# Typed attention layer: new tile lags and part order on the tensor, vector, scalar and sync engines

A Trainium2 kernel in raw Bass, reviewed for correctness before it was run.

## The reference

~~~python
import numpy as np
import jax
import jax.numpy as jnp
def _softmax(x, axis=-1):
    return jax.nn.softmax(x, axis=axis)
def _gelu(x):
    return jax.nn.gelu(x, approximate=True)
def _silu(x):
    return jax.nn.silu(x)
def _sigmoid(x):
    return jax.nn.sigmoid(x)
def _layernorm(x, axis=-1, eps=1e-05):
    m = jnp.mean(x, axis=axis, keepdims=True)
    v = jnp.var(x, axis=axis, keepdims=True)
    return (x - m) / jnp.sqrt(v + eps)
def _scatter_add(tgt, idx, src, axis=0):
    return tgt.at[idx].add(src)
def _segment_sum(src, seg, n):
    return jax.ops.segment_sum(src, seg, n)
kernel_name = 'mk_gnn_resnorm_d2_gnn_r8_15b642'
def setup_inputs(seed: int=0):
    np.random.seed(seed)
    _w = jnp.asarray
    def _rec_inputs():
        import jax
        import jax.numpy as jnp
        _gk = jax.random.key(seed)
        x = -0.0003713 + 1 * jax.random.normal(jax.random.fold_in(_gk, 1), (12500, 256), jnp.float32)
        src = jax.random.randint(jax.random.fold_in(_gk, 2), (200000,), 0, 12500, jnp.int32)
        dst = jax.random.randint(jax.random.fold_in(_gk, 3), (200000,), 0, 12500, jnp.int32)
        _o = jnp.argsort(dst, stable=True)
        src = src[_o]
        dst = dst[_o]
        edge_type_64 = jax.random.randint(jax.random.fold_in(_gk, 12), (200000,), 0, 64, jnp.int32)
        return (x, src, dst, edge_type_64)
    x, src, dst, edge_type_64 = _rec_inputs()
    def _L0_gnn_setup():
        import jax, jax.numpy as jnp
        import numpy as np
        N_NODES = 6250
        N_EDGES = 62500
        IN_DIM = 256
        HID = 64
        HEADS = 4
        N_REL = 64
        key = jax.random.key(seed)
        ks = jax.random.split(key, 16)
        s = 0.02
        return {'node_features': jax.random.normal(ks[0], (N_NODES, IN_DIM), jnp.float32), 'edge_index': jax.random.randint(ks[1], (2, N_EDGES), 0, N_NODES, jnp.int32), 'edge_relations': jax.random.randint(ks[2], (N_EDGES,), 0, N_REL, jnp.int32), 'query_emb': jax.random.normal(ks[3], (IN_DIM,), jnp.float32), 'Wq': jax.random.normal(ks[4], (IN_DIM, HID * HEADS), jnp.float32) * s, 'bq': jnp.zeros((HID * HEADS,), jnp.float32), 'Wk': jax.random.normal(ks[5], (IN_DIM, HID * HEADS), jnp.float32) * s, 'bk': jnp.zeros((HID * HEADS,), jnp.float32), 'Wv': jax.random.normal(ks[6], (IN_DIM, HID * HEADS), jnp.float32) * s, 'bv': jnp.zeros((HID * HEADS,), jnp.float32), 'rel_w': jax.random.normal(ks[7], (N_REL, HID), jnp.float32) * s, 'Wo': jax.random.normal(ks[8], (HID * HEADS, IN_DIM), jnp.float32) * s, 'bo': jnp.zeros((IN_DIM,), jnp.float32), 'gamma': jnp.ones((IN_DIM,), jnp.float32), 'beta': jnp.zeros((IN_DIM,), jnp.float32)}
    _L0_gnn_all = _L0_gnn_setup()
    _L0_gnn_in = {k: v for k, v in _L0_gnn_all.items() if k in ('query_emb', 'Wq', 'bq', 'Wk', 'bk', 'Wv', 'bv', 'rel_w', 'Wo', 'bo', 'gamma', 'beta')}
    del _L0_gnn_all
    def _L1_gnn_setup():
        import jax, jax.numpy as jnp
        import numpy as np
        N = 12500
        E = 200000
        IN = 256
        H = 4
        C = 64
        key = jax.random.key(seed)
        k1, k2, k3, k4, k5, k6 = jax.random.split(key, 6)
        x = jax.random.normal(k1, (N, IN), dtype=jnp.float32)
        edge_index = jax.random.randint(k2, (2, E), 0, N, dtype=jnp.int64)
        W = jax.random.normal(k3, (IN, H * C), dtype=jnp.float32) * (1.0 / np.sqrt(IN))
        att_src = jax.random.normal(k4, (H, C), dtype=jnp.float32) * 0.1
        att_dst = jax.random.normal(k5, (H, C), dtype=jnp.float32) * 0.1
        bias = jax.random.normal(k6, (H * C,), dtype=jnp.float32) * 0.01
        return {'x': x, 'edge_index': edge_index, 'W': W, 'att_src': att_src, 'att_dst': att_dst, 'bias': bias}
    _L1_gnn_all = _L1_gnn_setup()
    _L1_gnn_in = {k: v for k, v in _L1_gnn_all.items() if k in ('W', 'att_src', 'att_dst', 'bias')}
    del _L1_gnn_all
    return {'x': x, 'src': src, 'dst': dst, 'edge_type_64': edge_type_64, 'L0_gnn_query_emb': _L0_gnn_in['query_emb'], 'L0_gnn_Wq': _L0_gnn_in['Wq'], 'L0_gnn_bq': _L0_gnn_in['bq'], 'L0_gnn_Wk': _L0_gnn_in['Wk'], 'L0_gnn_bk': _L0_gnn_in['bk'], 'L0_gnn_Wv': _L0_gnn_in['Wv'], 'L0_gnn_bv': _L0_gnn_in['bv'], 'L0_gnn_rel_w': _L0_gnn_in['rel_w'], 'L0_gnn_Wo': _L0_gnn_in['Wo'], 'L0_gnn_bo': _L0_gnn_in['bo'], 'L0_gnn_gamma': _L0_gnn_in['gamma'], 'L0_gnn_beta': _L0_gnn_in['beta'], 'L1_gnn_W': _L1_gnn_in['W'], 'L1_gnn_att_src': _L1_gnn_in['att_src'], 'L1_gnn_att_dst': _L1_gnn_in['att_dst'], 'L1_gnn_bias': _L1_gnn_in['bias']}
def reference(x, src, dst, edge_type_64, L0_gnn_query_emb, L0_gnn_Wq, L0_gnn_bq, L0_gnn_Wk, L0_gnn_bk, L0_gnn_Wv, L0_gnn_bv, L0_gnn_rel_w, L0_gnn_Wo, L0_gnn_bo, L0_gnn_gamma, L0_gnn_beta, L1_gnn_W, L1_gnn_att_src, L1_gnn_att_dst, L1_gnn_bias):
    import jax
    import jax.numpy as jnp
    def _L0_gnn_ref(node_features, edge_index, edge_relations, query_emb, Wq, bq, Wk, bk, Wv, bv, rel_w, Wo, bo, gamma, beta):
        import jax, jax.numpy as jnp
        import numpy as np
        N_NODES = 6250
        N_EDGES = 62500
        IN_DIM = 256
        HID = 64
        HEADS = 4
        N_REL = 64
        N = node_features.shape[0]
        D = rel_w.shape[1]
        H = Wq.shape[1] // D
        enh = node_features + 0.1 * query_emb[None, :]
        Q = (enh @ Wq + bq).reshape(N, H, D)
        K = (enh @ Wk + bk).reshape(N, H, D)
        V = (enh @ Wv + bv).reshape(N, H, D)
        src, dst = (edge_index[0], edge_index[1])
        rel = rel_w[edge_relations]
        mod_k = K[src] + 0.2 * rel[:, None, :]
        scores = jnp.einsum('ehd,ehd->eh', Q[dst], mod_k) / D ** 0.5
        seg_max = jax.ops.segment_max(scores, dst, num_segments=N)
        ex = jnp.exp(scores - seg_max[dst])
        denom = jax.ops.segment_sum(ex, dst, num_segments=N)
        w = ex / denom[dst]
        agg = jax.ops.segment_sum(w[:, :, None] * V[src], dst, num_segments=N)
        deg = jax.ops.segment_sum(jnp.ones((src.shape[0],), jnp.float32), dst, num_segments=N)
        msgs = jnp.where(deg[:, None, None] > 0, agg, V)
        out = msgs.reshape(N, H * D) @ Wo + bo
        x = out + node_features
        mu = jnp.mean(x, axis=-1, keepdims=True)
        var = jnp.var(x, axis=-1, keepdims=True)
        return (x - mu) / jnp.sqrt(var + 1e-05) * gamma + beta
    def _L1_gnn_ref(x, edge_index, W, att_src, att_dst, bias):
        import jax, jax.numpy as jnp
        import numpy as np
        N = 12500
        E = 200000
        IN = 256
        H = 4
        C = 64
        n = x.shape[0]
        loops = jnp.arange(n, dtype=edge_index.dtype)
        src = jnp.concatenate([edge_index[0], loops])
        dst = jnp.concatenate([edge_index[1], loops])
        xp = (x @ W).reshape(n, H, C)
        a_src = jnp.einsum('nhc,hc->nh', xp, att_src)
        a_dst = jnp.einsum('nhc,hc->nh', xp, att_dst)
        alpha = jax.nn.leaky_relu(a_src[src] + a_dst[dst], negative_slope=0.2)
        amax = jax.ops.segment_max(alpha, dst, num_segments=n)
        amax = jnp.where(jnp.isfinite(amax), amax, 0.0)
        ex = jnp.exp(alpha - amax[dst])
        denom = jax.ops.segment_sum(ex, dst, num_segments=n)
        w = ex / denom[dst]
        msg = xp[src] * w[..., None]
        agg = jax.ops.segment_sum(msg, dst, num_segments=n)
        out = agg.reshape(n, H * C) + bias
        return jax.nn.elu(out)
    edge_index = jnp.stack([src, dst])
    x = _layernorm(x + _L0_gnn_ref(x, edge_index, edge_type_64, L0_gnn_query_emb, L0_gnn_Wq, L0_gnn_bq, L0_gnn_Wk, L0_gnn_bk, L0_gnn_Wv, L0_gnn_bv, L0_gnn_rel_w, L0_gnn_Wo, L0_gnn_bo, L0_gnn_gamma, L0_gnn_beta), axis=-1)
    x = _layernorm(x + _L1_gnn_ref(x, edge_index, L1_gnn_W, L1_gnn_att_src, L1_gnn_att_dst, L1_gnn_bias), axis=-1)
    return x
_drawn_inputs = setup_inputs
def setup_inputs(seed=0):
    import zlib
    import numpy as np
    out = dict(_drawn_inputs(seed))
    spreads = {'L0_gnn_bq': (0.0, 0.8),
     'L0_gnn_bk': (0.0, 2.0),
     'L0_gnn_bv': (0.0, 0.398),
     'L0_gnn_bo': (0.0, 0.1),
     'L0_gnn_gamma': (1.0, 0.2),
     'L0_gnn_beta': (0.0, 0.1)}
    factors = {'L0_gnn_query_emb': 8.0,
     'L0_gnn_Wq': 8.0,
     'L0_gnn_Wk': 8.0,
     'L0_gnn_Wv': 3.798,
     'L0_gnn_rel_w': 64.0,
     'L1_gnn_bias': 6.145}
    for name, (base, spread) in spreads.items():
        noise = np.random.default_rng([zlib.crc32(name.encode()), seed]).standard_normal(out[name].shape)
        drawn = base * np.exp(spread * noise) if base else spread * noise
        out[name] = jnp.asarray(drawn.astype(out[name].dtype))
    for name, factor in factors.items():
        out[name] = (out[name] * factor).astype(out[name].dtype)
    return out
~~~

## The kernel before

This version passed the check below.

Parts that the change does not touch are left out, as marked.

~~~python
from contextlib import ExitStack
import numpy as np
import concourse.bass as bass
from concourse import mybir
F32 = mybir.dt.float32
BF16 = mybir.dt.bfloat16
I32 = mybir.dt.int32
U8 = mybir.dt.uint8
ALU = mybir.AluOpType
ACT = mybir.ActivationFunctionType
AX = mybir.AxisListType.X
P = 128
N = 12500
E = 200000
D = 256
HEADS = 4
HC = 64
REL = 64
ROWS = -(-N // P)
NP = ROWS * P
BLOCKS = 4
AHEAD = 4
BIG = float(2.0 ** 100)
NOEDGE = -float(2.0 ** 90)
PAD_DST = 1 << 20
TN = 32
TPB = P // TN
CH = 3
MAIN = CH * P
SPILL = 32
SLOTS = MAIN + SPILL
TILES = -(-E // MAIN)
PER = 5
TROWS = -(-TILES // PER)
SPAN = PER * MAIN
PERIOD = 16
GROUP = 3
GAP = 4
POS = 20
SETTLE = 8
V = HC + 1
VW = HEADS * V
KV = D + VW
C1 = D + 2 * HEADS
V1 = VW + P + HEADS
AG = HC + 2
CALLS = TPB * CH
EARLY = 3
G_TILES = NP // TN
G_PAIRS = G_TILES // 2
G_CH = 4
G_MAIN = G_CH * P
G_LEFT = P
G_SLOTS = G_MAIN + G_LEFT
G_GT = G_TILES // TPB
G_PASSES = -(-E // G_MAIN)
G_UNROLL = 8
G_V1 = D + P
SAMPLE = 512
NS = -(-max(E + G_SLOTS, TROWS * SPAN + MAIN) // SAMPLE)
EP = NS * SAMPLE
C_ID = 0
C_NEG1 = C_ID + P
C_LATER = C_NEG1 + P
C_KEY1 = C_LATER + 1
C_COVER = C_KEY1 + 2
C_THIN = C_COVER + PER
C_TYPE = C_THIN + PER
C_CODE = C_TYPE + 1
C_FAST = C_CODE + 1
C_DIAG = C_FAST
C_THR = C_DIAG + TN
C_CMP = C_THR + TPB
C_NEG = C_CMP + 2
C_TAU = C_NEG + P
C_GRP = C_TAU + TPB
C_SLOT = C_GRP + TPB
C_PASS = C_SLOT + G_LEFT
C_CMP1 = C_PASS + G_PASSES
C_N = C_CMP1 + 2
FAR = float(2.0 ** 50)
# ... lines 82 to 165 left out
class Stage:
# ... lines 167 to 176 left out
    def sb(self, name, shape, dt=F32):
        return self.ctx.enter_context(self.nc.sbuf_tensor(f"{self.tag}_{name}", shape, dt))
    def ps(self, name, shape):
        return self.ctx.enter_context(self.nc.psum_tensor(f"{self.tag}_{name}", shape, F32))
    def sem(self, name):
        self.held.append(self.nc.alloc_semaphore(f"{self.tag}_{name}"))
# ... lines 183 to 197 left out
class BlockPart:
# ... lines 199 to 202 left out
    def at(self, t):
# ... lines 204 to 211 left out
        elif 0 <= b.n < self.count:
            self.fn(b)
def interleave(eng, first, *parts):
    assert (TILES - first) % PERIOD == 0
    def step(t):
# ... lines 217 to 227 left out
def first_nodes(k, eng, t, places):
    if t.slot(TPB) == 0:
        eng.load(places, k.first_row[:, bass.ds(t.n, TPB)])
    return eng.snap(places[t.slot(TPB)], min_val=0, max_val=N)
def sums_settled(eng, b, result_out, seen):
# ... lines 233 to 241 left out
ROOT_MAGIC = float(0x5F3759DF - (1 << 22) - (1 << 31))
ROOT_ROUNDS = 3
ROOT_STEPS = 1 + 3 * ROOT_ROUNDS
# ... lines 245 to 250 left out
class Kernel:
    def __init__(self, nc, ctx, inputs, out, flag):
# ... lines 253 to 258 left out
        dram = lambda name, shape, dt=F32: nc.dram_tensor(name, shape, dt).ap()
# ... lines 260 to 268 left out
def gat_kernel(nc, inputs, out):
    with ExitStack() as ctx:
        flag = ctx.enter_context(nc.sbuf_tensor("flag", [1, 1], I32))
# ... lines 272 to 282 left out
def make_tables(k):
    nc, cst = k.nc, k.cst
    R = slice(0, TROWS)
    WIDE = SPAN + SPILL
    with Stage(nc, "tab") as z:
# ... lines 288 to 310 left out
        edges = k.i["edges"]
        rows_of = lambda at, lo, width: bass.AP(edges.tensor, at * EP + lo, [[SPAN, TROWS], [1, width]])
        @block.sync
        def _(sp):
# ... lines 315 to 394 left out
def project_nodes(k):
    nc, cst, ident = k.nc, k.cst, k.ident
    scale = float(HC) ** -0.5
    with Stage(nc, "qkv") as z:
# ... lines 399 to 420 left out
        WEIGHTS = 8
        @block.sync
        def _(sp):
# ... lines 424 to 428 left out
            with nc.allow_non_contiguous_dma(reason="two vectors, once"):
                sp.dma_start(query[:], k.i["L0_gnn_query_emb"].rearrange("(a p) -> p a", p=P)).then_inc(weights_in, 16)
                sp.dma_start(bq[:], k.i["L0_gnn_bq"].rearrange("(a p) -> p a", p=P)).then_inc(weights_in, 16)
            def load(t):
                b = t.slot(AHEAD)
                if not t.known_below(AHEAD):
# ... lines 435 to 437 left out
            def clear(t):
                sp.dma_start(k.agg[:, bass.ds(t.n * P, P)].rearrange("a n h c -> n a (h c)"), zero[:]).then_inc(zero_out, 16)
            def store(t):
                b = t.slot(AHEAD)
                sp.wait_ge(kv_ready, t.n + 1)
# ... lines 443 to 446 left out
            sp.wait_ge(zero_ready, 1)
            in_turn(sp, (0, load), (4, store), (0, clear))
            sp.wait_ge(zero_out, 16 * ROWS)
            for b in range(AHEAD):
# ... lines 451 to 517 left out
                    act.wait_ge(kv_done, t.n - 1)
                act.copy(x_t[:, t.slot(2)], p_t[:, t.slot(2), 0:D]).then_inc(x_t_ready, 1)
            def queries(t):
                o = t.slot(AHEAD)
                act.wait_ge(q_done, t.n + 1)
                if not t.known_below(AHEAD):
                    act.wait_ge(q_out[o], 16 * t.use(AHEAD))
                for pair in range(2):
                    last = act.activation(q_now[:, o, :, pair], p_q[:, t.slot(2), pair * P:pair * P + P],
                                          ACT.Identity, bias=bq[:, pair:pair + 1], scale=scale)
                last.then_inc(q_ready, 1)
            act.wait_ge(bias_ready, 5)
            in_turn(act, (1, copy_turned), (2, queries))
        @block.gpsimd
        def _(pool):
            def keep(t):
                o = t.slot(AHEAD)
                pool.wait_ge(x_in[o], 16 * (t.use(AHEAD) + 1))
                pool.sem_inc(settled2, 1)
                pool.tensor_tensor(k.node_rows(t.n), x[:, o], beta[:], ALU.add).then_inc(kept, 1)
            pool.wait_ge(weights_in, 16 * WEIGHTS)
            in_turn(pool, (0, keep))
def attend_typed(k):
    nc, cst, ident = k.nc, k.cst, k.ident
    R, M, KEY, SCORE, TURN_LAG, LAG = 8, 4, 1, 3, 5, 6
    WEIGHTS = 12
    W1 = D + 2 * HEADS
    FIRST = 89
    HALF = PERIOD // 2
    PE_FIRST = 9
    with Stage(nc, "typed") as z:
        rows = z.sb("rows", [P, R, CH, KV])
        index = z.sb("index", [P, 4, CALLS], I32)
        kinds = z.sb("kinds", [P, 2, TPB, MAIN], U8)
        match = z.sb("match", [P, 2, TPB, SLOTS], U8)
        hit = z.sb("hit", [P, 2, MAIN], BF16)
        rel_a = z.sb("rel_a", [P, P], BF16)
        rel_b = z.sb("rel_b", [P, P], BF16)
        rel = z.sb("rel", [P, 2, MAIN])
        q = z.sb("q", [P, M, TN, 2])
        kt = z.sb("kt", [P, 2, 4 * MAIN + SPILL])
        far = z.sb("far", [P, SLOTS], BF16)
        weight = z.sb("weight", [P, 2, SLOTS])
        weight_t = z.sb("weight_t", [P, 2, 4 * P])
        col = z.sb("col", [P, 4, 2])
        MAXED, LOW = range(2)
        result = z.sb("result", [P, 4, AG])
        wo = z.sb("wo", [P, 2, D])
        w1 = z.sb("w1", [P, 2, W1])
# ... lines 567 to 612 left out
        def _(pool):
# ... lines 614 to 624 left out
            pool.wait_ge(setup, 1)
            interleave(pool, FIRST, TilePart(0, gather))
        @block.sync
        def _(sp):
            places = [sp.alloc_register(f"sp_first{j}") for j in range(TPB)]
            put_places = [sp.alloc_register(f"sp_put{j}") for j in range(TPB)]
            def fetch_index(g, at):
                sp.dma_start(index[:, g], k.idx[:, at]).then_inc(index_in[g], 16)
            def fetch(t):
                m = t.slot(M)
                node = first_nodes(k, sp, t, places)
# ... lines 636 to 651 left out
                    fetch_index((g + EARLY) % 4, bass.ds((group + EARLY) * CALLS, CALLS))
            def fetch_kinds(slot, at):
                sp.dma_start(kinds[:, slot], k.match[0, at, 0:MAIN].unsqueeze(0).broadcast_to((P, TPB, MAIN))).then_inc(kinds_in[slot], 16)
            def fetch_match(slot, at):
                sp.dma_start(match[:, slot], k.match[1, at].unsqueeze(0).broadcast_to((P, TPB, SLOTS))).then_inc(match_in[slot], 16)
            def put_out(t):
                m = t.slot(4)
                node = first_nodes(k, sp, t, put_places)
                sp.wait_ge(result_ready, t.n + 1)
                sp.sem_inc(slot_free, 1)
                sp.dma_start(k.agg[t.slot(2), bass.ds(node, TN)].rearrange("n h c -> h n c"), result[:, m]).then_inc(result_out[m], 16)
            def load(b):
                sums_settled(sp, b, result_out, slot_free)
                if not b.known_below(1):
                    sp.wait_ge(message_ready, TURN + b.n)
                sp.dma_start(agg[:], k.agg[:, bass.ds(b.n * P, P)].rearrange("a n h c -> n a (h c)")).then_inc(agg_in, 16)
            def store(b):
                sp.wait_ge(row1_ready, b.n + PROJECT + 2)
                sp.dma_start(k.xp[bass.ds(b.n * P, P), :], row1[:]).then_inc(row1_out, 16)
            for g in range(EARLY):
                fetch_index(g, slice(g * CALLS, g * CALLS + CALLS))
            fetch_kinds(0, slice(0, TPB))
            fetch_match(0, slice(0, TPB))
            sp.wait_ge(setup, 1)
            interleave(sp, FIRST, TilePart(8, put_out), TilePart(0, fetch), BlockPart(0, 0, load), BlockPart(6, 10, store))
            for j in range(4):
                sp.wait_ge(result_out[j], 16 * -(-(TILES - j) // 4))
            groups = TILES // TPB + EARLY
            for g in range(4):
                sp.wait_ge(index_in[g], 16 * -(-(groups - g) // 4))
            sp.wait_ge(row1_out, 16 * ROWS)
        @block.tensor
        def _(pe):
            def relate(t):
                pe.wait_ge(hit_ready, t.n + 1)
                if not t.known_below(1):
                    pe.wait_ge(rel_ready, t.n)
                pe.matmul(p_r[:, 0:MAIN], rel_a[:], hit[:, t.slot(2)], start=True, stop=False)
                pe.matmul(p_r[:, 0:MAIN], rel_b[:], hit[:, t.slot(2)], start=False, stop=True).then_inc(related, 1)
            def arrive(t):
                pe.wait_ge(rows_in[t.slot(R)], t.use(R) * (16 * CH) + 16 * CH)
                if not t.known_below(1):
                    pe.wait_ge(kt_ready, t.n)
                for pair in range(2):
                    for j in range(CH):
                        last = pe.transpose(p_kt[:, pair, j * P:j * P + P], rows[:, t.slot(R), j, pair * P:pair * P + P], ident)
                last.then_inc(kt_turned, 1)
            def turn_weights(t):
                pe.wait_ge(exp_done, t.n + 1)
                if not t.known_below(1):
# ... lines 702 to 704 left out
                pe.transpose(p_w[0:SPILL, MAIN:MAIN + P], weight[:, t.slot(2), MAIN:SLOTS], ident).then_inc(turned, 1)
            def score(t):
                m = t.slot(M)
                pe.wait_ge(q_in[m], t.use(M) * 16 + 16)
# ... lines 709 to 719 left out
                last.then_inc(scores_ready, 1)
            def aggregate(t, copied=None):
                pe.wait_ge(weight_t_ready, t.n + 1)
                if not t.known_below(1):
                    pe.wait_ge(result_ready, t.n)
                if copied is not None:
                    pe.wait_ge(message_t_ready, copied)
                for j in range(CH + 1):
                    v = rows[:, t.slot(R), j] if j < CH else rows[:, t.back(-1).slot(R), 0]
# ... lines 729 to 733 left out
            def update(v, n, static=False):
                within = lambda lag: not static or v - lag < ROWS
                pe.wait_ge(x1_t_ready, v + 1)
                if within(OUT):
                    pe.wait_ge(message_t_ready, v + 1)
                    pe.wait_ge(summed, v + 1)
                    pe.matmul(p_out, ones[:], bias_o[:], start=True, stop=False)
                    for a in range(2):
                        pe.matmul(p_out, message_t[:, a * P:a * P + P], wo[:, a], start=False, stop=a == 1)
                pe.wait_ge(row1_ready, v + 1)
                pe.matmul(p_1, ones[:], bias_1[:], start=True, stop=False)
                for a in range(2):
                    last = pe.matmul(p_1, x1_t[:, a * P:a * P + P], w1[:, a], start=False, stop=a == 1)
                last.then_inc(moved, 1)
                if within(TURN1):
                    pe.wait_ge(x1_ready, v + 1)
                    if within(TURN):
                        pe.wait_ge(message_ready, v + 1)
                        pe.wait_ge(result_ready, TILES if static else n - LAG)
                        for a in range(2):
                            pe.transpose(p_message[:, a * P:a * P + P], message[:, a * P:a * P + P], ident)
                    for a in range(2):
                        last = pe.transpose(p_x1[:, a * P:a * P + P], x1[:, a * P:a * P + P], ident)
                    last.then_inc(turned_both, 1)
            def step(t, copied=None):
                for part in (TilePart(TURN_LAG, turn_weights), TilePart(LAG, lambda b: aggregate(b, copied)), TilePart(SCORE, score),
                             TilePart(0, relate), TilePart(KEY, arrive)):
                    part.at(t)
            pe.wait_ge(setup, 1)
            for n in range(PE_FIRST):
                step(Step(0, n, HALF))
            with pe.Fori(0, (TILES - PE_FIRST) // PERIOD) as q_:
                with pe.Fori(0, 2) as half:
                    for c in range(PE_FIRST, PE_FIRST + HALF):
                        copied = None
                        if c == PE_FIRST:
                            copied = q_ * GROUP + half + 1
                        if c == PE_FIRST + GAP:
                            update(q_ * GROUP + half, q_ * PERIOD + half * HALF + c)
                            copied = q_ * GROUP + half + 2
                        step(Step(q_ * 2 + half, c, HALF), copied)
                update(q_ * GROUP + 2, q_ * PERIOD + PERIOD + PE_FIRST)
            v = (TILES - PE_FIRST) // PERIOD * GROUP
            for n in range(TILES, TILES + LAG):
                copied = v + 1 if n == TILES else None
                if n == TILES + GAP:
                    update(v, n)
                    v += 1
                    copied = v + 1
                step(Step(0, n, HALF), copied)
            while v - PROJECT < ROWS:
                update(v, TILES, True)
                v += 1
        @block.vector
        def _(v):
            def add_keys(t):
                both_pairs = lambda lo, hi: rel[:, t.slot(2), lo:hi].unsqueeze(1).broadcast_to((P, 2, hi - lo))
                v.wait_ge(kt_turned, t.n + 1)
                v.wait_ge(rel_ready, t.n + 1)
# ... lines 793 to 797 left out
                v.tensor_tensor(kt[:, :, lo:lo + MAIN], p_kt[:, :, 0:MAIN], both_pairs(0, MAIN), ALU.add).then_inc(kt_ready, 1)
            def copy_weights(t):
                if t.slot(2) == 0:
                    return
# ... lines 802 to 804 left out
                v.tensor_copy(weight_t[:, t.slot(2)], p_w[:]).then_inc(weight_t_ready, 1)
            def prepare(t):
                slab = t.slot(2 * TPB) // TPB
                if t.slot(TPB) == 0:
# ... lines 809 to 811 left out
                v.tensor_scalar(hit[:, t.slot(2)], kinds[:, slab, t.slot(TPB), 0:MAIN], cst[:, C_TYPE:C_TYPE + 1], None,
                                ALU.is_equal).then_inc(hit_ready, 1)
            def lower_bound(t):
                c, m = t.slot(2), t.slot(4)
                v.wait_ge(scores_ready, t.n + 1)
# ... lines 817 to 925 left out
                v.wait_ge(init_done, count)
                init(v.tensor_copy(to[0:3, 0:D], whole))
                v.wait_ge(init_done, count)
                init(v.tensor_tensor(whole, whole, to[0:3, 0:D], ALU.subtract))
                init(v.tensor_scalar(y[0:3, 0], to[0:3, 0:D], cst[0:3, C_ID:C_ID + 1], None, ALU.mult))
                v.wait_ge(init_done, count)
                init(v.tensor_copy(to[0:3, 0:D], whole))
                v.wait_ge(init_done, count)
                init(v.tensor_tensor(whole, whole, to[0:3, 0:D], ALU.subtract))
                init(v.scalar_tensor_tensor(y[0:3, 1], to[0:3, 0:D], cst[0:3, C_ID + 1:C_ID + 2], y[0:3, 0], ALU.mult, ALU.add))
                v.wait_ge(init_done, count)
                init(v.scalar_tensor_tensor(to[0:3, 0:D], whole, cst[0:3, C_ID + 2:C_ID + 3], y[0:3, 1], ALU.mult, ALU.add))
            for side in range(2):
                for a in range(2):
                    init(v.tensor_tensor(prod[:, side, a], w1[:, a, 0:D], att[:, side], ALU.mult))
            v.wait_ge(init_done, count)
            for side in range(2):
                at = D + side * HEADS
                init(v.tensor_reduce(w1[:, :, at:at + HEADS], prod[:, side].rearrange("p a (h c) -> p a h c", h=HEADS), AX, ALU.add))
            v.wait_ge(init_done, count)
            v.sem_inc(message_ready, TURN)
            v.sem_inc(summed, OUT + 1)
            v.sem_inc(x1_ready, TURN1)
            v.sem_inc(setup, 1)
            interleave(v, FIRST, TilePart(TURN_LAG + 2, copy_weights), TilePart(SCORE + 2, lower_bound), TilePart(0, prepare), TilePart(KEY + 2, add_keys),
                       BlockPart(3, 5, normalize), BlockPart(4, 2, sum_up), BlockPart(4, 8, end_norm), BlockPart(6, 5, vary), BlockPart(5, 0, join),
                       BlockPart(7, 0, guess_root, ROWS + 8), BlockPart(8, 0, refine_root, ROWS + 8))
        @block.scalar
        def _(act):
            def set_apart(t):
                slab = t.slot(2 * TPB) // TPB
                if t.slot(TPB) == 0:
                    act.wait_ge(match_in[slab], t.use(2 * TPB) * 16 + 16)
                if not t.known_below(1):
                    act.wait_ge(max_ready, t.n)
                act.activation(far[:], match[:, slab, t.slot(TPB)], ACT.Square, bias=cst[:, C_CODE:C_CODE + 1],
                               scale=FAR).then_inc(far_ready, 1)
            def copy_relations(t):
                act.wait_ge(related, t.n + 1)
                if not t.known_below(2):
                    act.wait_ge(kt_ready, t.n - 1)
                act.copy(rel[:, t.slot(2)], p_r[:, 0:MAIN]).then_inc(rel_ready, 1)
            def copy_weights(t):
                if t.slot(2) == 1:
                    return
                act.wait_ge(turned, t.n + 1)
                if not t.known_below(2):
                    act.wait_ge(agg_done, t.n - 1)
                act.copy(weight_t[:, t.slot(2)], p_w[:]).then_inc(weight_t_ready, 1)
            def weigh(t):
                c = t.slot(2)
                act.wait_ge(low_ready, t.n + 1)
                act.activation(weight[:, c], weight[:, c], ACT.Exp, bias=col[:, t.slot(4), LOW:LOW + 1]).then_inc(exp_done, 1)
            def put(t):
                m = t.slot(4)
                act.wait_ge(agg_done, t.n + 1)
                if not t.known_below(4):
                    act.wait_ge(result_out[m], t.use(4) * 16)
                act.copy(result[:, m, 0:V], p_o[:, 0:V]).then_inc(result_ready, 1)
            def copy_message(b):
                act.wait_ge(turned_both, b.n + TURN + 1)
                act.wait_ge(moved, b.n + OUT)
# ... lines 988 to 995 left out
                act.wait_ge(x1_ready, b.n + TURN1 + 1)
                act.copy(k.node_rows(b.n), x1[:]).then_inc(x1_kept, 1)
            def copy_row(b):
                act.wait_ge(moved, b.n + PROJECT + 1)
                if not b.known_below(1):
                    act.wait_ge(row1_out, b.n * 16)
                act.copy(row1[:, VW:VW + P].rearrange("p (h n) -> p h n", n=TN), p_1[:, D:D + HEADS].unsqueeze(2).broadcast_to((P, HEADS, TN)))
                act.copy(row1[:, VW + P:V1], p_1[:, D + HEADS:W1])
                act.copy(row1[:, 0:VW].rearrange("p (h c) -> p h c", h=HEADS)[:, :, 0:HC],
                         p_1[:, 0:D].rearrange("p (h c) -> p h c", h=HEADS)).then_inc(row1_ready, 1)
            act.dma_start(wo[:], k.i["L0_gnn_Wo"].rearrange("(a p) n -> p a n", p=P)).then_inc(weights_in, 16)
            act.dma_start(w1[:, :, 0:D], k.i["L1_gnn_W"].rearrange("(a p) n -> p a n", p=P)).then_inc(weights_in, 16)
            for a, name in enumerate(("L1_gnn_att_src", "L1_gnn_att_dst")):
                act.dma_start(att[:, a], k.i[name].rearrange("(o h) c -> o (h c)", o=1).broadcast_to((P, D))).then_inc(weights_in, 16)
            for a, name in enumerate(("L0_gnn_bo", "L0_gnn_beta", "L1_gnn_bias")):
                act.dma_start(spare[:, a], k.i[name].rearrange("(o n) -> o n", o=1).broadcast_to((3, D))).then_inc(weights_in, 16)
            act.dma_start(gamma[:], row(k, "L0_gnn_gamma")).then_inc(weights_in, 16)
            for lo in range(0, P, REL):
                for half in range(2):
                    act.dma_start(rel_w[lo:lo + REL, 0, half * HC:half * HC + HC], k.i["L0_gnn_rel_w"]).then_inc(weights_in, 16)
            act.sem_inc(message_t_ready, OUT)
            act.sem_inc(x1_t_ready, PROJECT)
            act.sem_inc(row1_ready, PROJECT + 1)
            act.wait_ge(setup, 1)
            interleave(act, FIRST, BlockPart(2, 1, copy_message), TilePart(TURN_LAG + 1, copy_weights), TilePart(LAG + 1, put), TilePart(SCORE + 1, weigh), TilePart(1, copy_relations), TilePart(SCORE, set_apart),
                       BlockPart(4, 9, copy_x1), BlockPart(4, 10, copy_row), BlockPart(5, 8, keep_x1))
def attend_plain(k):
    nc, cst, ident = k.nc, k.cst, k.ident
    R, M, SCORE, TURN_LAG, LAG = 8, 4, 1, 3, 4
    LOADS = 16
    FIRST = 73
    HALF = PERIOD // 2
    A_SRC, A_DST = VW, VW + P
    with Stage(nc, "plain") as z:
        rows = z.sb("rows", [P, R, CH, V1])
        index = z.sb("index", [P, 4, CALLS], I32)
        match = z.sb("match", [P, 2, TPB, SLOTS], U8)
        far = z.sb("far", [P, 2, SLOTS], BF16)
        a_dst = z.sb("a_dst", [P, M, 1])
        alpha = z.sb("alpha", [P, 2, SLOTS])
        raw = z.sb("raw", [P, 2])
        weight = z.sb("weight", [P, 2, SLOTS])
        weight_t = z.sb("weight_t", [P, 2, 4 * P])
        col = z.sb("col", [P, 4, 3])
        MAXED, LOW, KEEP = range(3)
        result = z.sb("result", [P, 4, AG])
        one = z.sb("one", [P, 1])
        agg = z.sb("agg", [P, 2, HEADS * AG])
        own = z.sb("own", [P, GROUP, V1])
# ... lines 1045 to 1055 left out
        h = z.sb("h", [P, D])
        part = z.sb("part", [P, D])
        grown = z.sb("grown", [P, D])
        kept = z.sb("kept", [P, D])
# ... lines 1060 to 1084 left out
        def _(pool):
# ... lines 1086 to 1096 left out
            pool.wait_ge(setup, 1)
            interleave(pool, FIRST, TilePart(0, gather))
        @block.sync
        def _(sp):
            places = [sp.alloc_register(f"sp_place{j}") for j in range(TPB)]
            put_places = [sp.alloc_register(f"sp_put1_{j}") for j in range(TPB)]
            def fetch_index(g, at):
                sp.dma_start(index[:, g], k.idx[:, at]).then_inc(index_in[g], 16)
            def fetch(t):
                m = t.slot(M)
                node = first_nodes(k, sp, t, places)
# ... lines 1108 to 1121 left out
            def fetch_slab(slot, at):
                sp.dma_start(match[:, slot], k.match[1, at].unsqueeze(0).broadcast_to((P, TPB, SLOTS))).then_inc(slab_in[slot], 16)
            def put_out(t):
                m = t.slot(4)
                node = first_nodes(k, sp, t, put_places)
                sp.wait_ge(result_ready, t.n + 1)
                sp.sem_inc(slot_free, 1)
                sp.dma_start(k.agg[t.slot(2), bass.ds(node, TN)].rearrange("n h c -> h n c"), result[:, m]).then_inc(result_out[m], 16)
            def load(b):
                o = b.slot(GROUP)
                if not b.known_below(GROUP):
# ... lines 1133 to 1137 left out
                sp.dma_start(agg[:], k.agg[:, bass.ds(b.n * P, P)].rearrange("a n h c -> n a (h c)")).then_inc(agg_in, 16)
            def store(b):
                o = b.slot(GROUP)
                sp.wait_ge(res_ready, b.n + 1)
# ... lines 1142 to 1145 left out
            sp.wait_ge(setup, 1)
            interleave(sp, FIRST, TilePart(7, put_out), TilePart(0, fetch), BlockPart(1, 3, store), BlockPart(0, 0, load))
            for j in range(4):
                sp.wait_ge(result_out[j], 16 * -(-(TILES - j) // 4))
# ... lines 1150 to 1155 left out
        def _(pe):
            def turn_weights(t):
                pe.wait_ge(exp_done, t.n + 1)
                if not t.known_below(2):
# ... lines 1160 to 1162 left out
                pe.transpose(p_w[0:SPILL, t.slot(2), MAIN:MAIN + P], weight[:, t.slot(2), MAIN:SLOTS], ident).then_inc(turned, 1)
            def score(t):
                c, r = t.slot(2), t.slot(R)
                if not t.known_below(2):
# ... lines 1167 to 1177 left out
                last.then_inc(scores_ready, 1)
            def aggregate(t):
                pe.wait_ge(weight_t_ready, t.n + 1)
                if not t.known_below(2):
# ... lines 1182 to 1191 left out
            pe.wait_ge(setup, 1)
            parts = (TilePart(TURN_LAG, turn_weights), TilePart(SCORE, score), TilePart(LAG, aggregate))
            def step(t):
                for each in parts:
# ... lines 1196 to 1198 left out
            with pe.Fori(0, (TILES - HALF - 1) // HALF) as q:
                for c in range(HALF + 1, 2 * HALF + 1):
                    step(Step(q, c, HALF))
            for n in range(TILES, TILES + LAG):
                step(Step(0, n, HALF))
        @block.vector
        def _(v):
            def copy_weights(t):
                v.wait_ge(turned, t.n + 1)
                if not t.known_below(2):
                    v.wait_ge(agg_done, t.n - 1)
                v.tensor_copy(weight_t[:, t.slot(2)], p_w[:, t.slot(2)]).then_inc(weight_t_ready, 1)
            def lower_bound(t):
                c, m = t.slot(2), t.slot(4)
                v.wait_ge(moved, t.n + 1)
# ... lines 1214 to 1258 left out
            def gather_parts(b):
                o = b.slot(GROUP)
                v.wait_ge(share_ready, b.n + 1)
                v.tensor_tensor(part[:].rearrange("p (h c) -> p h c", h=HEADS), both[:, o, :, 0:HC],
                                share[:, 0].unsqueeze(2).broadcast_to((P, HEADS, HC)), ALU.mult).then_inc(part_ready, 1)
                v.wait_ge(part_ready, b.n + 1)
                v.wait_ge(self_done, b.n + 1)
                if not b.known_below(1):
                    v.wait_ge(grown_ready, b.n)
                v.tensor_tensor(h[:], part[:], self_part[:], ALU.add).then_inc(h_ready, 1)
            def finish(b):
                v.wait_ge(h_ready, b.n + 1)
# ... lines 1271 to 1301 left out
            v.sem_inc(setup, 1)
            interleave(v, FIRST, TilePart(TURN_LAG, copy_weights), TilePart(SCORE, lower_bound),
                       BlockPart(2, 0, join), BlockPart(3, 1, gather_parts), BlockPart(4, 0, weigh_parts),
                       BlockPart(5, 1, finish), BlockPart(6, 1, end_norm))
        @block.scalar
        def _(act):
            def set_apart(t):
                slab = t.slot(2 * TPB) // TPB
                if t.slot(TPB) == 0:
# ... lines 1311 to 1315 left out
            def move(t):
# ... lines 1317 to 1321 left out
                act.activation(alpha[:, c], p_s[:, c, 0:SLOTS], ACT.Identity, bias=a_dst[:, m]).then_inc(moved, 1)
            def weigh(t):
                c = t.slot(2)
                if not t.known_below(2):
# ... lines 1326 to 1328 left out
                act.activation(weight[:, c], alpha[:, c], ACT.Exp, bias=col[:, t.slot(4), LOW:LOW + 1]).then_inc(exp_done, 1)
            def put(t):
                m = t.slot(4)
                act.wait_ge(agg_done, t.n + 1)
# ... lines 1333 to 1361 left out
class General:
    def __init__(self, nc, ctx, inputs, out):
# ... lines 1364 to 1379 left out
        dram = lambda name, shape, dt=F32: nc.dram_tensor("gen_" + name, shape, dt).ap()
# ... lines 1381 to 1540 left out
def set_windows(k, tag, first):
# ... lines 1542 to 1570 left out
    with Stage(nc, tag + "c") as z:
# ... lines 1572 to 1574 left out
        def _(sp):
            places = [sp.alloc_register(f"{tag}_place{j}") for j in range(TPB)]
            with sp.Fori(0, ROWS) as q:
                copy_windows_of(k, sp, q * TPB, places, copied)
            sp.wait_ge(copied, 16 * G_TILES)
def copy_windows_of(k, eng, tile, places, copied):
    eng.load(places, k.starts_row[:, bass.ds(tile, len(places))])
    for j, place in enumerate(places):
        first = eng.snap(place, min_val=0, max_val=E)
        eng.dma_start(k.windows[bass.ds(tile + j, 1)].rearrange("t a w -> (t a) w"),
                      k.i["edges"][:, bass.ds(first, G_MAIN)]).then_inc(copied, 16)
def prepare_windows(k, tag, shared=False):
    nc, cst = k.nc, k.cst
# ... lines 1588 to 1670 left out
def project_qkv(k):
    nc, cst = k.nc, k.cst
    scale = float(HC) ** -0.5
    LN = 14
    with Stage(nc, "gqkv") as z:
# ... lines 1676 to 1706 left out
        def _(sp):
# ... lines 1708 to 1715 left out
            for half in range(2):
                sp.dma_start(rel2[:, half * HC:half * HC + HC], k.i["L0_gnn_rel_w"]).then_inc(weights_in, 16)
            def store(t):
                b = t.slot(AHEAD)
                sp.wait_ge(kv_ready, t.n + 1)
                sp.dma_start(k.kv[bass.ds(t.n * P, P), :], kv[:, b]).then_inc(kv_out[b], 16)
                sp.dma_start(k.agg[bass.ds(t.n * P, P), :], kv[:, b, D:2 * D]).then_inc(kv_out[b], 16)
            def load(t):
                if not t.known_below(AHEAD):
                    sp.wait_ge(enh_ready, t.n - AHEAD + 1)
# ... lines 1726 to 1729 left out
            in_turn(sp, (0, load), (4, store), (0, copy_windows))
            sp.wait_ge(copied, 16 * (G_TILES // 2))
            for b in range(AHEAD):
                sp.wait_ge(kv_out[b], 32 * blocks_of(b))
# ... lines 1734 to 1868 left out
def attention(k, layer, tag):
# ... lines 1870 to 1877 left out
    R = 8
    B = 2 if layer else 1
    M = 4
    KEYS = 1 if layer else 0
    LAG = 2
    with Stage(nc, tag) as z:
# ... lines 1884 to 1894 left out
        MAXED, SUM, SELF, WHOLE, INV, RAW = range(6)
# ... lines 1896 to 1923 left out
        MATCHED = 16 if layer else 48
# ... lines 1925 to 1969 left out
        def _(pe):
            def turn_keys(t):
# ... lines 1972 to 1988 left out
                last.then_inc(kt_turned, 1)
            def turn_weights(t):
                pe.wait_ge(exp_done, t.n + 1)
                if not t.known_below(1):
# ... lines 1993 to 1995 left out
                last.then_inc(turned, 1)
            def score(t):
                b, c = t.slot(4), t.slot(2)
                ls, pair_number, _ = pair_of(t)
# ... lines 2000 to 2020 left out
                last.then_inc(scores_ready, 1)
            def aggregate(t):
                ls, _, _ = pair_of(t)
                pe.wait_ge(weight_t_ready, t.n + 1)
# ... lines 2025 to 2036 left out
        def _(v):
            then = Chain(v, order, 2)
            def sums(t):
# ... lines 2040 to 2046 left out
                then(v.reciprocal(col[:, c, INV:INV + 1], col[:, c, WHOLE:WHOLE + 1]))
            def copy_weights(t):
                v.wait_ge(turned, t.n + 1)
                if not t.known_below(1):
                    v.wait_ge(agg_done, t.n)
                v.tensor_copy(weight_t[:], p_w[:, 0:G_SLOTS]).then_inc(weight_t_ready, 1)
            def put_result(t):
# ... lines 2054 to 2060 left out
                v.tensor_scalar(result[:, o], joined[:], col[:, c, INV:INV + 1], None, ALU.mult).then_inc(result_ready, 1)
            def prepare(t):
                b, c, m = t.slot(TPB), t.slot(2), t.slot(M)
                v.wait_ge(match_in[m], t.use(M) * MATCHED + MATCHED)
# ... lines 2065 to 2075 left out
            def copy_keys(t):
                if not layer:
# ... lines 2078 to 2083 left out
                    v.tensor_copy(kt[:, t.slot(2), 1], p_kt[:, 1]).then_inc(kt1_ready, 1)
            def lower_bound(t):
                c = t.slot(2)
                v.wait_ge(scores_ready, t.n + 1)
# ... lines 2088 to 2115 left out
        def _(act):
            def copy_keys(t):
                if not layer:
                    act.wait_ge(kt_turned, t.n + 1)
                    act.copy(kt[:, t.slot(2), 0], p_kt[:, 0]).then_inc(kt0_ready, 1)
            def weigh(t):
                c, m = t.slot(2), t.slot(4)
                if not t.known_below(2):
# ... lines 2124 to 2130 left out
                act.activation(col[:, m, SELF:SELF + 1], k.logit[:, bass.ds(t.n, 1)], ACT.Exp, bias=low).then_inc(self_done, 1)
            def put(t):
                c = t.slot(2)
                act.wait_ge(result_ready, t.n + 1)
# ... lines 2135 to 2138 left out
def between_layers(k):
    nc, cst, ident = k.nc, k.cst, k.ident
    with Stage(nc, "gmid") as z:
# ... lines 2142 to 2179 left out
        WEIGHTS = 7
        @block.sync
        def _(sp):
# ... lines 2183 to 2186 left out
            for a, name in enumerate(("L1_gnn_att_src", "L1_gnn_att_dst")):
                sp.dma_start(att[:, a], k.i[name].rearrange("(o h) c -> o (h c)", o=1).broadcast_to((P, D))).then_inc(weights_in, 16)
            def store(t):
                b = t.slot(AHEAD)
                sp.wait_ge(x1_ready, t.n + 1)
# ... lines 2192 to 2194 left out
                sp.dma_start(k.agg[bass.ds(t.n * P, P), :], row1[:, b, 0:D]).then_inc(row1_out[b], 16)
            def load(t):
                b = t.slot(AHEAD)
                if not t.known_below(AHEAD):
# ... lines 2199 to 2377 left out
def finish(k):
    nc = k.nc
    with Stage(nc, "gfin") as z:
# ... lines 2381 to 2402 left out
        def _(sp):
            sp.dma_start(bias[:], row(k, "L1_gnn_bias")).then_inc(bias_in, 16)
            def store(t):
                b = t.slot(AHEAD)
                sp.wait_ge(res_ready, t.n + 1)
# ... lines 2408 to 2508 left out
def kernel(**inputs):
# ... lines 2510 to 2522 left out
    aps = {name: nc.dram_tensor(f"in_{name}", a.shape, _mybir.dt.from_np(a.dtype), kind="ExternalInput").ap()
           for name, a in given.items()}
    out = nc.dram_tensor("out_dram", (NP, D), _mybir.dt.float32, kind="ExternalOutput").ap()
# ... lines 2526 to 2529 left out
~~~

## The change

The change re-pipelines the typed attention pass so that each engine meets its inputs in the order in which they become ready. Scoring moves to lag 4, and aggregation moves to lag 5 at the end of the PE step, in the same step as the weight transposes of the same tile. Key addition, hit preparation, relation copies and the output DMA are shifted to match. The row ring should free a slot one step sooner, and the engines should spend less time waiting on each other.

~~~diff
--- before.py
+++ after.py
@@ -538,9 +538,9 @@
             pool.wait_ge(weights_in, 16 * WEIGHTS)
             in_turn(pool, (0, keep))
 def attend_typed(k):
     nc, cst, ident = k.nc, k.cst, k.ident
-    R, M, KEY, SCORE, TURN_LAG, LAG = 8, 4, 1, 3, 5, 6
+    R, M, KEY, SCORE, TURN_LAG, LAG = 8, 4, 1, 4, 5, 5
     WEIGHTS = 12
     W1 = D + 2 * HEADS
     FIRST = 89
     HALF = PERIOD // 2
@@ -672,9 +672,9 @@
                 fetch_index(g, slice(g * CALLS, g * CALLS + CALLS))
             fetch_kinds(0, slice(0, TPB))
             fetch_match(0, slice(0, TPB))
             sp.wait_ge(setup, 1)
-            interleave(sp, FIRST, TilePart(8, put_out), TilePart(0, fetch), BlockPart(0, 0, load), BlockPart(6, 10, store))
+            interleave(sp, FIRST, TilePart(7, put_out), TilePart(0, fetch), BlockPart(0, 0, load), BlockPart(6, 10, store))
             for j in range(4):
                 sp.wait_ge(result_out[j], 16 * -(-(TILES - j) // 4))
             groups = TILES // TPB + EARLY
             for g in range(4):
@@ -755,10 +755,10 @@
                     for a in range(2):
                         last = pe.transpose(p_x1[:, a * P:a * P + P], x1[:, a * P:a * P + P], ident)
                     last.then_inc(turned_both, 1)
             def step(t, copied=None):
-                for part in (TilePart(TURN_LAG, turn_weights), TilePart(LAG, lambda b: aggregate(b, copied)), TilePart(SCORE, score),
-                             TilePart(0, relate), TilePart(KEY, arrive)):
+                for part in (TilePart(SCORE, score), TilePart(TURN_LAG, turn_weights), TilePart(0, relate), TilePart(KEY, arrive),
+                             TilePart(LAG, lambda b: aggregate(b, copied))):
                     part.at(t)
             pe.wait_ge(setup, 1)
             for n in range(PE_FIRST):
                 step(Step(0, n, HALF))
@@ -946,9 +946,9 @@
             v.sem_inc(message_ready, TURN)
             v.sem_inc(summed, OUT + 1)
             v.sem_inc(x1_ready, TURN1)
             v.sem_inc(setup, 1)
-            interleave(v, FIRST, TilePart(TURN_LAG + 2, copy_weights), TilePart(SCORE + 2, lower_bound), TilePart(0, prepare), TilePart(KEY + 2, add_keys),
+            interleave(v, FIRST, TilePart(KEY + 3, add_keys), TilePart(SCORE + 2, lower_bound), TilePart(TURN_LAG + 2, copy_weights), TilePart(1, prepare),
                        BlockPart(3, 5, normalize), BlockPart(4, 2, sum_up), BlockPart(4, 8, end_norm), BlockPart(6, 5, vary), BlockPart(5, 0, join),
                        BlockPart(7, 0, guess_root, ROWS + 8), BlockPart(8, 0, refine_root, ROWS + 8))
         @block.scalar
         def _(act):
@@ -1016,9 +1016,9 @@
             act.sem_inc(message_t_ready, OUT)
             act.sem_inc(x1_t_ready, PROJECT)
             act.sem_inc(row1_ready, PROJECT + 1)
             act.wait_ge(setup, 1)
-            interleave(act, FIRST, BlockPart(2, 1, copy_message), TilePart(TURN_LAG + 1, copy_weights), TilePart(LAG + 1, put), TilePart(SCORE + 1, weigh), TilePart(1, copy_relations), TilePart(SCORE, set_apart),
+            interleave(act, FIRST, BlockPart(2, 1, copy_message), TilePart(LAG + 2, put), TilePart(2, copy_relations), TilePart(TURN_LAG + 1, copy_weights), TilePart(SCORE + 1, weigh), TilePart(SCORE, set_apart),
                        BlockPart(4, 9, copy_x1), BlockPart(4, 10, copy_row), BlockPart(5, 8, keep_x1))
 def attend_plain(k):
     nc, cst, ident = k.nc, k.cst, k.ident
     R, M, SCORE, TURN_LAG, LAG = 8, 4, 1, 3, 4
~~~

## The check

The check is the build for the chip, then a run in the instruction-level simulator with its race detector on. The run must end, and the outputs must be finite and agree with the reference within bounds. The ways it can end:

A. it passes
B. a data race: two accesses to the same memory (SBUF, PSUM or DRAM) that nothing orders, a PSUM bank conflict among them
C. a semaphore race: a wait that different increments can meet, or an increment or clear that is not ordered with a wait and can change what the wait sees
D. deadlock or hang: instructions wait on each other for ever, whether the build finds the cycle, the simulator stops, or the run times out
E. NaN or inf turns up in an output or on the way
F. wrong values: finite, but they differ from the reference by more than the check allows
G. a read of memory that was never written or still holds another tile's data, or an access out of bounds
H. the build refuses the kernel: no space, an operand or instruction that the hardware rules do not allow, or a check of the builder such as low-precision accumulation
I. the chip stops the program with an error

## The review, before the run

Each engine runs its own step stream, so the test for a cycle is to write each wait as "engine X at step s needs engine Y at step s'".

**Tile parts**
- `score(t-4)` opens PE step t. With the spill columns it needs keys through t-3, which `add_keys` writes first in DVE step t+1. That needs `arrive(t-3)` at PE t-2 and `copy_relations(t-3)` at ACT t-1. Safe.
- `relate(t)` needs `prepare(t)` at DVE t+1 and `copy_relations(t-1)` at ACT t+1. The ACT step first needs `put(t-6)`, whose aggregate is at PE t-1. Safe.
- `arrive(t-1)` needs `add_keys(t-2)`, first in DVE t+2. Safe.
- `aggregate(t-5)` needs `copy_weights(t-5)` at ACT t+1 or DVE t+2, and `put(t-6)` at ACT t+1. None of these needs a later PE part. Safe when no block work intervenes.
- The four-slot key ring stays covered. `add_keys(n)` follows `lower_bound(n-3)`, which has already seen `score(n-3)`.
- Row slots free earlier: aggregation moves to lag 5.
- The PE tail `range(TILES, TILES + LAG)` still reaches the last aggregate and still contains `TILES + GAP`.
- `result_out[m]` increments stay ordered through `put`'s wait on the older store.
- No shape, dtype or arithmetic changes.

**Block parts**
These were not shifted. The place deserving least trust is the loop through `update(v, n)`, `copy_message` and `put`.

`update(v, n)` runs on PE just before step n. Before transposing the message it executes `pe.wait_ge(result_ready, TILES if static else n - LAG)`. Only afterwards does it increment `turned_both`. `copy_message` waits on that increment with `act.wait_ge(turned_both, b.n + TURN + 1)`. The aggregate of step n then waits for `copy_message` through `copied`.

The old schedule fixes the ACT step of `copy_message`:
- The old wait was `result_ready >= n-6`, meaning `put(n-7)`. At lag 7 that is ACT step n, so `copy_message`, first in ACT's list, had to come after step n.
- The old aggregate in PE step n was tile n-6 and waited for `copy_message`. `put(n-6)` sits in ACT step n+1, so `copy_message` had to precede it.
- `copy_message` therefore sits at the head of ACT step n+1. This agrees with `BlockPart(2, 1, copy_message)`, `POS = 20` and `GAP = 4`: block 0 lands at 20+4+2 = 26, and the matching PE update is at n = 25.

In the new schedule `LAG` is 5, so the same line waits for `result_ready >= n-5`, meaning `put(n-6)`. `TilePart(LAG + 2, put)` keeps the lag at 7, so `put(n-6)` is in ACT step n+1. It is listed after `copy_message`, whose position did not move.

- PE in `update` waits for `put(n-6)`.
- ACT waits in `copy_message` for that update's `turned_both`, and reaches `put(n-6)` only afterwards.

With numbers, PE before step 25 wants `result_ready >= 20`, which is `put(19)` in ACT step 26. ACT step 26 begins with `copy_message(0)`, which waits for that update's transposes. Neither can advance. `aggregate(19)` finished at PE step 24, so the result exists and only its copy is stuck behind the block part.

Earlier updates, at n = 13 and 21, escape. They have no block to copy yet, and their `copied` thresholds are met by the initial increment of `message_t_ready`.

The derivation assumes `OUT` is `TURN + 1`. The single message buffers require it: a larger gap would let the next transposes overwrite `p_message` before it is copied. Moving `put` ahead of `copy_message`, or giving it lag 6, would break this cycle.

Chances: A 9%, B 4%, C 2%, D 82%, E 0.5%, F 1%, G 0.5%, H 0.5%, I 0.5%.
Forecast: D

## The result

The version deadlocked.

~~~text
DeadlockException: Deadlock detected!
simulate(): machine quiescent with 13 timeline(s) still parked — deadlock:
  core 0 I-1193: parked on SemWait { wait: SyncWait { sync_type: semaphore, id: 141, ant_name: Some("typed_agg_done"), wait_mode: sem_ge_imm, wait_value: Some(21), wait_reg: None }, receive_overhead_ns: 8 }
  core 0 I-2589: parked on SemWait { wait: SyncWait { sync_type: semaphore, id: 134, ant_name: Some("typed_scores_ready"), wait_mode: sem_ge_imm, wait_value: Some(22), wait_reg: None }, receive_overhead_ns: 0 }
  core 0 I-5428: parked on DeviceAcquire { device: Engine { engine: PE, component: WAIT_STAGE }, role: OTHER, parts: DeviceParts { mask: 65535, mode: 0 } }
  core 0 I-5428: parked on SemWait { wait: SyncWait { sync_type: semaphore, id: 142, ant_name: Some("typed_result_ready"), wait_mode: sem_ge_reg, wait_value: None, wait_reg: Some("PE_tmp_5425") }, receive_overhead_ns: 29 }
  core 0 I-5429: parked on DeviceAcquire { device: Engine { engine: PE, component: WAIT_STAGE }, role: OTHER, parts: DeviceParts { mask: 65535, mode: 0 } }
  core 0 I-5430: parked on DeviceAcquire { device: Engine { engine: PE, component: WAIT_STAGE }, role: OTHER, parts: DeviceParts { mask: 65535, mode: 0 } }
  core 0 I-5431: parked on DeviceAcquire { device: Engine { engine: PE, component: WAIT_STAGE }, role: OTHER, parts: DeviceParts { mask: 65535, mode: 0 } }
  core 0 I-5432: parked on DeviceAcquire { device: Engine { engine: PE, component: WAIT_STAGE }, role: OTHER, parts: DeviceParts { mask: 65535, mode: 0 } }
  core 0 I-6143: parked on SemWait { wait: SyncWait { sync_type: semaphore, id: 134, ant_name: Some("typed_scores_ready"), wait_mode: sem_ge_imm, wait_value: Some(22), wait_reg: None }, receive_overhead_ns: 11 }
  core 0 I-8745: parked on SemWait { wait: SyncWait { sync_type: semaphore, id: 150, ant_name: Some("typed_turned_both"), wait_mode: sem_ge_imm, wait_value: Some(3), wait_reg: None }, receive_overhead_ns: 4 }
  Core 0: PE waits for ACT, ACT waits for PE.
  The program has branches, so an instruction said to be still to come may never run.
  Core 0: PE is stuck at I-5428 (Matmult, kernel.py:754): typed_result_ready (Sem142) is 19 and must be >= 20. ACT I-8749 (TensorCopy, kernel.py:984) would add 1, but comes 3 instructions after I-8745, where ACT is stuck; 85 more instructions would add to it.
[cut]
~~~

## The repair

A later version passed the same check. Against the failing version:

~~~diff
--- before.py
+++ after.py
@@ -533,19 +533,19 @@
             def keep(t):
                 o = t.slot(AHEAD)
                 pool.wait_ge(x_in[o], 16 * (t.use(AHEAD) + 1))
                 pool.sem_inc(settled2, 1)
                 pool.tensor_tensor(k.node_rows(t.n), x[:, o], beta[:], ALU.add).then_inc(kept, 1)
             pool.wait_ge(weights_in, 16 * WEIGHTS)
             in_turn(pool, (0, keep))
 def attend_typed(k):
     nc, cst, ident = k.nc, k.cst, k.ident
-    R, M, KEY, SCORE, TURN_LAG, LAG = 8, 4, 1, 4, 5, 5
+    R, M, KEY, SCORE, TURN_LAG, LAG = 8, 4, 1, 3, 4, 5
     WEIGHTS = 12
     W1 = D + 2 * HEADS
     FIRST = 89
     HALF = PERIOD // 2
     PE_FIRST = 9
     with Stage(nc, "typed") as z:
         rows = z.sb("rows", [P, R, CH, KV])
         index = z.sb("index", [P, 4, CALLS], I32)
         kinds = z.sb("kinds", [P, 2, TPB, MAIN], U8)
@@ -750,20 +750,20 @@
                     if within(TURN):
                         pe.wait_ge(message_ready, v + 1)
                         pe.wait_ge(result_ready, TILES if static else n - LAG)
                         for a in range(2):
                             pe.transpose(p_message[:, a * P:a * P + P], message[:, a * P:a * P + P], ident)
                     for a in range(2):
                         last = pe.transpose(p_x1[:, a * P:a * P + P], x1[:, a * P:a * P + P], ident)
                     last.then_inc(turned_both, 1)
             def step(t, copied=None):
-                for part in (TilePart(SCORE, score), TilePart(TURN_LAG, turn_weights), TilePart(0, relate), TilePart(KEY, arrive),
-                             TilePart(LAG, lambda b: aggregate(b, copied))):
+                for part in (TilePart(0, relate), TilePart(KEY, arrive), TilePart(LAG, lambda b: aggregate(b, copied)),
+                             TilePart(SCORE, score), TilePart(TURN_LAG, turn_weights)):
                     part.at(t)
             pe.wait_ge(setup, 1)
             for n in range(PE_FIRST):
                 step(Step(0, n, HALF))
             with pe.Fori(0, (TILES - PE_FIRST) // PERIOD) as q_:
                 with pe.Fori(0, 2) as half:
                     for c in range(PE_FIRST, PE_FIRST + HALF):
                         copied = None
                         if c == PE_FIRST:
@@ -941,19 +941,19 @@
             v.wait_ge(init_done, count)
             for side in range(2):
                 at = D + side * HEADS
                 init(v.tensor_reduce(w1[:, :, at:at + HEADS], prod[:, side].rearrange("p a (h c) -> p a h c", h=HEADS), AX, ALU.add))
             v.wait_ge(init_done, count)
             v.sem_inc(message_ready, TURN)
             v.sem_inc(summed, OUT + 1)
             v.sem_inc(x1_ready, TURN1)
             v.sem_inc(setup, 1)
-            interleave(v, FIRST, TilePart(KEY + 3, add_keys), TilePart(SCORE + 2, lower_bound), TilePart(TURN_LAG + 2, copy_weights), TilePart(1, prepare),
+            interleave(v, FIRST, TilePart(TURN_LAG + 3, copy_weights), TilePart(1, prepare), TilePart(KEY + 2, add_keys), TilePart(SCORE + 2, lower_bound),
                        BlockPart(3, 5, normalize), BlockPart(4, 2, sum_up), BlockPart(4, 8, end_norm), BlockPart(6, 5, vary), BlockPart(5, 0, join),
                        BlockPart(7, 0, guess_root, ROWS + 8), BlockPart(8, 0, refine_root, ROWS + 8))
         @block.scalar
         def _(act):
             def set_apart(t):
                 slab = t.slot(2 * TPB) // TPB
                 if t.slot(TPB) == 0:
                     act.wait_ge(match_in[slab], t.use(2 * TPB) * 16 + 16)
                 if not t.known_below(1):
@@ -1011,19 +1011,19 @@
                 act.dma_start(spare[:, a], k.i[name].rearrange("(o n) -> o n", o=1).broadcast_to((3, D))).then_inc(weights_in, 16)
             act.dma_start(gamma[:], row(k, "L0_gnn_gamma")).then_inc(weights_in, 16)
             for lo in range(0, P, REL):
                 for half in range(2):
                     act.dma_start(rel_w[lo:lo + REL, 0, half * HC:half * HC + HC], k.i["L0_gnn_rel_w"]).then_inc(weights_in, 16)
             act.sem_inc(message_t_ready, OUT)
             act.sem_inc(x1_t_ready, PROJECT)
             act.sem_inc(row1_ready, PROJECT + 1)
             act.wait_ge(setup, 1)
-            interleave(act, FIRST, BlockPart(2, 1, copy_message), TilePart(LAG + 2, put), TilePart(2, copy_relations), TilePart(TURN_LAG + 1, copy_weights), TilePart(SCORE + 1, weigh), TilePart(SCORE, set_apart),
+            interleave(act, FIRST, TilePart(TURN_LAG + 2, copy_weights), TilePart(SCORE + 2, weigh), BlockPart(2, 1, copy_message), TilePart(1, copy_relations), TilePart(SCORE + 1, set_apart), TilePart(LAG + 1, put),
                        BlockPart(4, 9, copy_x1), BlockPart(4, 10, copy_row), BlockPart(5, 8, keep_x1))
 def attend_plain(k):
     nc, cst, ident = k.nc, k.cst, k.ident
     R, M, SCORE, TURN_LAG, LAG = 8, 4, 1, 3, 4
     LOADS = 16
     FIRST = 73
     HALF = PERIOD // 2
     A_SRC, A_DST = VW, VW + P
     with Stage(nc, "plain") as z:
~~~

## Which parts matter

Each of these was run through the same check:

- the repair without its part at lines 759 to 760 (from `for part in (TilePart(SCORE, score), TilePart(TURN_LAG, turn_weights),`) of the failing version: passed the check
- the repair without its part at lines 950 to 950 (from `interleave(v, FIRST, TilePart(KEY + 3, add_keys), TilePart(SCORE + 2, `) of the failing version: passed the check
- only the part of the repair at lines 542 to 542 (from `R, M, KEY, SCORE, TURN_LAG, LAG = 8, 4, 1, 4, 5, 5`) of the failing version: deadlocked, as before
- only the part of the repair at lines 759 to 760 (from `for part in (TilePart(SCORE, score), TilePart(TURN_LAG, turn_weights),`) of the failing version: deadlocked, as before
- only the part of the repair at lines 950 to 950 (from `interleave(v, FIRST, TilePart(KEY + 3, add_keys), TilePart(SCORE + 2, `) of the failing version: deadlocked, as before
- only the part of the repair at lines 1020 to 1020 (from `interleave(act, FIRST, BlockPart(2, 1, copy_message), TilePart(LAG + 2`) of the failing version: deadlocked, as before

## Why

The change lowers `LAG` from 6 to 5 but leaves the result copy at seven steps behind: `TilePart(LAG + 1, put)` became `TilePart(LAG + 2, put)`. A wait in `update` uses the same constant, `pe.wait_ge(result_ready, TILES if static else n - LAG)`. It now asks for one more tile than ACT has copied at that point.

**Order on PE.** In the first trip of the `q_` loop, `update` runs at n = 13, at n = 21, and then as `update(q_ * GROUP + 2, ...)` at n = 25, before PE step 25. At n = 25 the wait is `result_ready >= 20`, and it is met by `put(19)`. It stands before the message transposes of line 754, and those stand before `last.then_inc(turned_both, 1)`.

**Order on ACT.** With lag 7, `put(19)` belongs to ACT step 26. `BlockPart(2, 1, copy_message)` heads the ACT list, and the copy for block 0 falls at the head of that step. It waits for `turned_both >= b.n + TURN + 1`.

**The cycle.** PE waits in the third update for `put(19)`. ACT has not reached `put(19)`, because it waits in `copy_message` for that update's `turned_both`.

The tool shows this. `typed_result_ready` is 19 and must reach 20 at a Matmult on line 754. ACT is parked on `typed_turned_both` 3, and the copy that would add the missing one comes three instructions later. The value 3 fits `copy_message(0)` with `TURN` = 2. The other parked waits, `scores_ready` 22 and `agg_done` 21, need PE step 25, which follows the stuck update.

In general the wait needs `put(n - LAG - 1)`, in ACT step n + (put's lag − `LAG`) − 1. With a difference of 1, as before the change, that is step n. With a difference of 2 it is step n + 1, behind `copy_message`.

**The repair.** The ACT line removes this cycle. `TilePart(LAG + 1, put)` puts `put(19)` in ACT step 25, ahead of `copy_message(0)`. For this cycle that restores the order and is a cure.

That line alone still deadlocked. By the printed code the reason is another cycle. With `TURN_LAG` still 5, the line's `TilePart(TURN_LAG + 2, copy_weights)` has lag 7, while `put` has lag 6. ACT then meets `put(0)` before `copy_weights(0)`. `put(0)` waits for `aggregate(0)`, which waits for those weights, and ACT copies the even tiles.

Line 542, with `TURN_LAG` 4, brings `copy_weights` to lag 6, first in the step, with `put` last of the tile parts. Line 542 alone leaves `put` at `LAG + 2`, so the first cycle remains.

Neither the PE order (lines 759 to 760) nor the DVE order (line 950) is needed taken singly, because the repair passed without the one and, in another run, without the other. Each alone deadlocked; `put` stayed where it was, so the first cycle remained. The PE order alone also puts `aggregate` before `turn_weights` of the same tile, both at lag 5.

**Not settled.** The repair without both line 759 and line 950 at once was not run. The tool messages of the four single-part runs are not printed, so their exact cycles are read from the code.

A smaller repair to try is to move `TilePart(LAG + 2, put)` ahead of `BlockPart(2, 1, copy_message)` in the failing ACT list. `put(19)` needs `aggregate(19)` of PE step 24 and the earlier store of its result slot, `put_out(15)`. This was not run.

## On a chip

It would hang on a chip too. The skill page "Debugging Trainium Hangs" names an unsatisfiable set of semaphore waits as a cause of hangs, and the page on PSUM says ScalarE's queue is strict FIFO and matmuls start in program order, so neither side could pass its wait. The run would end in the execution timeout.

## The review in hindsight

The review was right, with exact numbers: "PE before step 25 wants `result_ready >= 20`, which is `put(19)` in ACT step 26. ACT step 26 begins with `copy_message(0)`". The deciding step was to treat the unshifted block parts as the least trusted place. It then re-read the wait `n - LAG` with the new constant while `put` kept lag 7. It recovered ACT's position of `copy_message` from the schedule that had passed.

The closing remedy, moving `put` ahead "or giving it lag 6, would break this cycle", holds for this cycle but is incomplete. Lag 6 in the failing ACT list opens another cycle, which the review does not mention. `TilePart(LAG + 1, put)` would stand before `TilePart(TURN_LAG + 1, copy_weights)`, also lag 6. ACT would then meet `put(0)` before `copy_weights(0)`, while `aggregate(0)` needs those weights. Listing the lags of `put` and `copy_weights` side by side shows it. The remedy was not run.

## What to carry to other kernels

When a lag constant changes in a software pipeline, find every wait computed from it, including waits in rarely run block code, and recount which step of the other engine satisfies each one. Steady-state parts can all be consistent while a block part placed between the waiter and its producer closes a cycle. Check a proposed lag shift on one engine against every other part in that engine's list: here the repaired ACT line alone still deadlocked, and it needed the matching change of lag constants.
